# A change to a kernel

A Trainium2 kernel in raw Bass. Each change is traced through the code before it is run; then its result is given, and at the end why.

## The inputs

The reference program's inputs, by name, type and shape:

~~~text
L0_attn_x: float32 [1, 1024, 256]
L0_attn_w_qkv: float32 [256, 768]
L0_attn_w_g: float32 [256, 256]
L0_attn_w_proj: float32 [256, 256]
L0_attn_gn_weight: float32 [256]
L0_attn_gn_bias: float32 [256]
L0_ffn_gate_w: float32 [256, 768]
L0_ffn_up_w: float32 [256, 768]
L0_ffn_down_w: float32 [768, 256]
L0_ffn_gate_scale: float32 [768]
L0_ffn_up_scale: float32 [768]
L0_ffn_down_scale: float32 [256]
~~~

## The kernel

This version passes the check below. Parts that the changes do not touch are left out, as marked.

~~~python
from contextlib import ExitStack
import numpy as np
import concourse.bass as bass
from concourse import mybir
F32, F32R, F16, U32 = mybir.dt.float32, mybir.dt.float32r, mybir.dt.float16, mybir.dt.uint32
ALU = mybir.AluOpType
ACT = mybir.ActivationFunctionType
AX = mybir.AxisListType
P = 128
T, C, I = 1024, 256, 768
H, D = 16, 16
NT = T // P
KC = C // P
NI = I // P
TH = 4
GT = TH * P
NG = NT // TH
HG = 4
EPS = 1e-5
EXP_BITS, HALF_BIT = 0x7F800000, 0x00400000
GRID = 2.0 ** -20
GRID_MIN = 1.5 * 2.0 ** -6
W_SCALE = 144.0
CUTS = [0, 128, 384, 768]
PIECES = [(m, a, b) for a, b in zip(CUTS, CUTS[1:]) for m in ("gate", "up")] + [("down", 0, 3), ("down", 3, 6)]
SUB_ON_POOL = [0, 1, 2, 3, 4, 6]
def subs(n):
    on_pool = sum(q < n for q in SUB_ON_POOL)
    return n - on_pool, on_pool
PRODUCTS = ([(g, i) for g in range(NG) for i in range(3)] + [(g, i) for g in range(NG) for i in range(3, NI)]
            + [(g, i) for g in range(NG, 2 * NG) for i in range(NI)])
PIECES_NEEDED = [2, 4, 4, 6, 6, 6]
REST_ON_POOL = [0, 1, 2, 6, 8, 11]
FUSE_SLOTS = 4
SG_SLOTS = 4
WARM_UP = 5
def rests(n):
    on_pool = sum(j < n for j in REST_ON_POOL)
    return n - on_pool, on_pool
def products_until(g, i):
    return PRODUCTS.index((g, i)) + 1
def rotation_table():
    f = np.float32
    dim_scale = (np.arange(0, C, 2, dtype=f) + f(0.4 * C)) / f(1.4 * C)
    pos = np.arange(T, dtype=f)
    scale = dim_scale[None, :] ** (pos[:, None] / f(512.0))
    inv_freq = f(1.0) / f(10000.0) ** (np.arange(0, C, 2, dtype=f) / f(C))
    angle = pos[:, None] * inv_freq[None, :]
    cos = (np.cos(angle) * scale).astype(np.float64)
    sin = (np.sin(angle) * scale).astype(np.float64)
    head = np.arange(C // 2) * 2 // D
    log_gamma = np.log1p(-(2.0 ** (-5.0 - head)))
    grow = np.exp(pos.astype(np.float64)[:, None] * log_gamma[None, :])
    q, k = grow * D ** -0.5, 1.0 / grow
    return np.concatenate([cos * q, cos * k, sin * q, sin * k], 1).astype(f)
def masks():
    p = np.arange(P)
    return np.concatenate([
        np.eye(P), p[:, None] <= p[None, :], p[:, None] // D == p[None, :] // D,
        (p[:, None] // D) % 2 == np.arange(2)[None, :],
    ], 1).astype(np.float32)
def macaron(nc, x, w_qkv, w_g, w_proj, gn_w, gn_b, gate_w, up_w, down_w, gate_s, up_s, down_s,
            rotation_t, mask_t, out):
    with ExitStack() as ctx:
        def sb(name, shape, dt=F32):
            return ctx.enter_context(nc.sbuf_tensor(name, shape, dt))
        def sem(name):
            return ctx.enter_context(nc.semaphore(name))
        xt = sb("xt", [P, NT, C])
        x1 = sb("x1", [P, NT, C])
        raw = sb("raw", [P, 3 * KC * I])
        grid = sb("grid", [P, 2, KC * 384])
        w16 = sb("w16", [P, 2, KC * 384], F16)
        wr = {m: sb(f"{m}_r", [P, KC * I], F32R) for m in ("gate", "up", "down")}
        wqkv = sb("wqkv", [P, KC, 3 * C])
        wg = sb("wg", [P, KC, C])
        wp = sb("wp", [P, KC, C])
        msk = sb("msk", [P, 3 * P + 2])
        rows = sb("rows", [2 * NI + 2 * KC, P])
        vec = sb("vec", [P, 2 * NI + 2 * KC])
        ds = sb("ds", [P, C])
        neg_half = sb("neg_half", [P, H])
        warm = sb("warm", [P, 1])
        stats = sb("stats", [P, 3 * NT, 6])
        mv = sb("mv", [P, 3 * NT, 2])
        ve = sb("ve", [P, 3 * NT])
        rstd = sb("rstd", [P, 3 * NT])
        h = sb("h", [P, TH, C])
        hh = sb("hh", [P, 2, KC, NG, GT], F32R)
        gact = sb("gact", [P, 2, GT])
        fuse = sb("fuse", [P, FUSE_SLOTS, GT])
        fhi = sb("fhi", [P, NG, NI, GT], F32R)
        flo = sb("flo", [P, NG, NI, GT], F32R)
        yd = sb("yd", [P, 2, C])
        h2 = sb("h2", [P, 2, KC, P])
        rc = sb("rc", [P, 2 * C])
        rs = sb("rs", [P, 2 * C])
        rot = sb("rot", [P, 2, 2 * C])
        qT = sb("qT", [P, KC, P])
        qM = sb("qM", [P, KC, 2, P])
        kT = sb("kT", [P, KC, P])
        v2 = sb("v2", [P, 2, H, 2 * D])
        sc = sb("sc", [P, HG, KC, 2, P])
        kvm = sb("kvm", [P, KC, P])
        state = sb("state", [P, 2, KC, P])
        yT = sb("yT", [P, 2, KC, P])
        gsum = sb("gsum", [P, H])
        gd = sb("gd", [P, 2, C])
        gsq = sb("gsq", [P, C])
        gvar = sb("gvar", [P, H])
        gve = sb("gve", [P, H])
        grstd = sb("grstd", [P, 2, H])
        gn = sb("gn", [P, C])
        sg = sb("sg", [P, SG_SLOTS, KC, P])
        ga = sb("ga", [P, KC, P])
        go = sb("go", [P, KC, P])
        hhi, hlo = hh[:, 0], hh[:, 1]
        raws = {m: raw[:, i * KC * I:(i + 1) * KC * I] for i, m in enumerate(("gate", "up", "down"))}
        rotation = raw[:, 0:NT * 2 * C].rearrange("p (t c) -> p t c", t=NT)
        early = 2 * KC * I // (2 * C)
        ident, causal, own = msk[:, 0:P], msk[:, P:2 * P], msk[:, 2 * P:3 * P]
        gate_col, up_col = vec[:, 0:NI], vec[:, NI:2 * NI]
        gnw_col, gnb_col = vec[:, 2 * NI:2 * NI + KC], vec[:, 2 * NI + KC:2 * NI + 2 * KC]
        v_own = [v2[:, b].rearrange("p (a e) w -> p a (e w)", e=2).rearrange("p a (u w) -> p a u w", w=D)[:, :, 0::3]
                 for b in range(2)]
        def piece(base, q):
            m, a, b = PIECES[q]
            if m == "down":
                return base[:, a * C:b * C].rearrange("p (k n) -> p k n", k=b - a)
            return base.rearrange("p (k n) -> p k n", k=KC)[:, :, a:b]
        def packed(ring, q):
            m, a, b = PIECES[q]
            k, n = (b - a, C) if m == "down" else (KC, b - a)
            return ring[:, q % 2, 0:k * n].rearrange("p (k n) -> p k n", k=k)
        bank = [ctx.enter_context(nc.psum_tensor(f"bank{i}", [P, 512], F32)) for i in range(8)]
        turn = [(bank[0], bank[1])] * 2 + [(bank[1], bank[2]), (bank[5], bank[6])]
        pairs = [[(bank[2], bank[3]), (bank[4], bank[5])], [(bank[1], bank[2]), (bank[3], bank[4])]]
        downs = [bank[6], bank[7]] * TH + [bank[i] for i in (7, 0, 7, 0, 7, 0, 5, 6)]
        b_y, b_kv, b_qk, b_vg = bank[0][:, 0:C], bank[0][:, C:2 * C], bank[1], bank[2]
        b_sc = bank[3:7]
        b_qkT, b_turn = b_sc[0], b_sc[1]
        b_turned_y = [bank[7]] * (NT - 1) + [bank[5]]
# ... lines 143 to 146 left out
        wqkv_in, wg_in, wp_in, early_in, late_in, stored = (
            sem(n) for n in ("wqkv_in", "wg_in", "wp_in", "early_in", "late_in", "stored"))
        exp_done, clip_done, added, sub_dve, sub_pool, half_done, w_ready = (
            sem(n) for n in ("exp_done", "clip_done", "added", "sub_dve", "sub_pool", "half_done", "w_ready"))
        vec_turned, vec_done, ds_done, const_done, v_zero = (
            sem(n) for n in ("vec_turned", "vec_done", "ds_done", "const_done", "v_zero"))
        stats_done, aggr_done, ve_done, rstd_done, h_done, turned = (
            sem(n) for n in ("stats_done", "aggr_done", "ve_done", "rstd_done", "h_done", "turned"))
        hhi_done, hlo_done, gate_done, up_done, silu_done, fuse_done, fhi_done, flo_dve = (
            sem(n) for n in ("hhi_done", "hlo_done", "gate_done", "up_done", "silu_done", "fuse_done",
                             "fhi_done", "flo_dve"))
        flo_pool = sem("flo_pool")
        down_done, yd_done, x1_done, out_done = (sem(n) for n in ("down_done", "yd_done", "x1_done", "out_done"))
        h2_done, qk_done, rc_done, rs_done, rot_done, vg_done, v_done, sg_done = (
            sem(n) for n in ("h2_done", "qk_done", "rc_done", "rs_done", "rot_done", "vg_done", "v_done", "sg_done"))
        qk_turned, qk_copied, qT_copied = (sem(n) for n in ("qk_turned", "qk_copied", "qT_copied"))
        sc_done, sc_masked, y_half, kv_done, kvm_done, state_done = (
            sem(n) for n in ("sc_done", "sc_masked", "y_half", "kv_done", "kvm_done", "state_done"))
        yT_done, y_turned, gsum_done, gd_done, gsq_done, gvar_done, gve_done, grstd_done, gn_done = (
            sem(n) for n in ("yT_done", "y_turned", "gsum_done", "gd_done", "gsq_done", "gvar_done", "gve_done",
                             "grstd_done", "gn_done"))
        gn_turned, ga_done, go_done, proj_done, x2_done = (
            sem(n) for n in ("gn_turned", "ga_done", "go_done", "proj_done", "x2_done"))
        root_groups = ([(g * TH, (g + 1) * TH) for g in range(NG)] + [(n, n + 1) for n in range(NT, 2 * NT)]
                       + [(2 * NT, 2 * NT + TH - 1), (2 * NT + TH - 1, 2 * NT + TH), (2 * NT + TH, 3 * NT - 2),
                          (3 * NT - 2, 3 * NT)])
        def roots_until(n):
            return next(i for i, (a, b) in enumerate(root_groups) if a <= n < b) + 1
        block = ctx.enter_context(nc.Block())
        @block.sync
        def _(sp):
            x_dram = x.rearrange("b (g t p) c -> (b g) p t c", g=NG, p=P)
            out_dram = out.rearrange("b (t p) c -> (b t) p c", p=P)
            w_dram = {"gate": gate_w.rearrange("(k p) n -> p k n", p=P), "up": up_w.rearrange("(k p) n -> p k n", p=P),
                      "down": down_w.rearrange("(k p) n -> p k n", p=P)}
            def load_piece(q):
                m, a, b = PIECES[q]
                src = w_dram[m][:, a:b, :] if m == "down" else w_dram[m][:, :, a:b]
                sp.dma_start(piece(raws[m], q), src).then_inc(raw_in[q], 16)
            load_piece(0)
            sp.dma_start(xt[:, 0:TH, :], x_dram[0]).then_inc(x_in[0], 16)
            load_piece(1)
            load_piece(2)
            sp.dma_start(msk[:, :], mask_t).then_inc(mask_in, 16)
            for src, at, n in ((gate_s, 0, NI), (up_s, NI, NI), (gn_w, 2 * NI, KC), (gn_b, 2 * NI + KC, KC)):
                sp.dma_start(rows[at:at + n, :], src.rearrange("(i p) -> i p", p=P)).then_inc(rows_in, 16)
            sp.dma_start(xt[:, TH:NT, :], x_dram[1]).then_inc(x_in[1], 16)
            for q in range(3, len(PIECES)):
                load_piece(q)
# ... lines 196 to 211 left out
        def _(pool):
            def subtract(q):
                pool.wait_ge(added, q + 1)
                pool.tensor_tensor(packed(grid, q), piece(raws[PIECES[q][0]], q), packed(grid, q),
                                   ALU.subtract).then_inc(sub_pool, 1)
            def roots(i):
                a, b = root_groups[i]
                pool.wait_ge(aggr_done, b)
                pool.tensor_scalar(ve[:, a:b], mv[:, a:b, 1], EPS, None, ALU.add).then_inc(ve_done, 1)
                pool.wait_ge(ve_done, i + 1)
                pool.tensor_tensor(rstd[:, a:b], ve[:, a:b], neg_half[:, 0:b - a], ALU.pow).then_inc(rstd_done, 1)
            def rest_f(j):
                pool.wait_ge(fhi_done, j + 1)
                g, i = PRODUCTS[j]
                pool.tensor_tensor(flo[:, g % NG, i, :], fuse[:, j % FUSE_SLOTS, :], fhi[:, g % NG, i, :].bitcast(F32),
                                   ALU.subtract).then_inc(flo_pool, 1)
            def add_down(t):
                pool.wait_ge(yd_done, t + 1)
                pool.tensor_tensor(x1[:, t, :], yd[:, t % 2, :], xt[:, t, :], ALU.add).then_inc(x1_done, 1)
            def group_roots(c):
                pool.wait_ge(gvar_done, c + 1)
                if c >= 1:
                    pool.wait_ge(grstd_done, c)
                pool.tensor_scalar(gve[:, :], gvar[:, :], 1.0 / D, EPS, ALU.mult, ALU.add).then_inc(gve_done, 1)
                pool.wait_ge(gve_done, c + 1)
                if c >= 2:
                    pool.wait_ge(gn_done, c - 1)
                pool.tensor_tensor(grstd[:, c % 2], gve[:, :], neg_half[:, :], ALU.pow).then_inc(grstd_done, 1)
            def add_state(c):
                pool.wait_ge(kvm_done, c + 1)
                if c >= 2:
                    pool.wait_ge(state_done, c - 1)
                    pool.wait_ge(gn_done, c - 1)
                pool.wait_ge(y_half, KC * c)
                pool.tensor_tensor(state[:, (c + 1) % 2], state[:, c % 2], kvm[:, :, :], ALU.add).then_inc(state_done, 1)
            pool.memset(neg_half[:, :], -0.5).then_inc(const_done, 1)
            pool.memset(v2[:, :, :, :], 0.0).then_inc(v_zero, 1)
# ... lines 249 to 287 left out
        def _(act):
            def to_half(q):
                if q in SUB_ON_POOL:
                    act.wait_ge(sub_pool, subs(q + 1)[1])
                else:
                    act.wait_ge(sub_dve, subs(q + 1)[0])
                if q >= 2:
                    act.wait_ge(w_ready, q - 1)
                nc.scalar.activation(packed(w16, q), packed(grid, q), ACT.Copy,
                                     scale=W_SCALE / GRID).then_inc(half_done, 1)
            def to_weights(q):
                act.wait_ge(half_done, q + 1)
                nc.scalar.activation(piece(wr[PIECES[q][0]][:, :], q), packed(w16, q), ACT.Copy).then_inc(w_ready, 1)
            def split_h(g, k):
                act.wait_ge(turned, (g if g < NG else g + NG) * TH + TH)
                if g >= NG:
                    act.wait_ge(up_done, NG * NI)
                nc.scalar.activation(hhi[:, k, g % NG, :], turn[g][k][:, :], ACT.Copy).then_inc(hhi_done, 1)
            def silu(j):
                if j == 0:
                    act.wait_ge(vec_done, 2)
                act.wait_ge(gate_done, j + 1)
                if j >= 2:
                    act.wait_ge(fuse_done, j - 1)
                i = PRODUCTS[j][1]
                nc.scalar.activation(gact[:, j % 2, :], pairs[j // (NG * NI)][j % 2][0][:, :], ACT.Silu,
                                     scale=gate_col[:, i:i + 1]).then_inc(silu_done, 1)
            def split_f(j):
                act.wait_ge(fuse_done, j + 1)
                if j >= NG * NI:
                    act.wait_ge(down_done, NT)
                g, i = PRODUCTS[j]
                nc.scalar.activation(fhi[:, g % NG, i, :], fuse[:, j % FUSE_SLOTS, :], ACT.Copy).then_inc(fhi_done, 1)
            def copy_h2(c):
                act.wait_ge(turned, NT + c + 1)
                if c >= 2:
                    act.wait_ge(qk_done, c - 1)
                    act.wait_ge(vg_done, c - 1)
                nc.scalar.activation(h2[:, c % 2, :, :], b_turn[:, 0:C].rearrange("p (k t) -> p k t", k=KC),
                                     ACT.Copy).then_inc(h2_done, 1)
            def copy_v(c):
                act.wait_ge(vg_done, c + 1)
                if c == 0:
                    act.wait_ge(v_zero, 1)
                if c >= 2:
                    act.wait_ge(kv_done, c - 1)
                    act.wait_ge(y_half, KC * (c - 1))
                nc.scalar.activation(v_own[c % 2], b_vg[:, 0:C].rearrange("p (a e w) -> p a e w", e=2, w=D),
                                     ACT.Copy).then_inc(v_done, 1)
                if c >= SG_SLOTS:
                    act.wait_ge(go_done, c - SG_SLOTS + 1)
                nc.scalar.activation(sg[:, c % SG_SLOTS, :, :], b_vg[:, C:2 * C].rearrange("p (k t) -> p k t", k=KC),
                                     ACT.Silu).then_inc(sg_done, 1)
            def copy_qk(c):
                act.wait_ge(qk_turned, c + 1)
                if c >= 1:
                    act.wait_ge(sc_done, c)
                q_src, k_src = (b_qkT[:, a:a + C].rearrange("p (k t) -> p k t", k=KC) for a in (0, C))
                nc.scalar.activation(kT[:, :, :], k_src, ACT.Copy)
                for m in range(2):
                    last = nc.scalar.activation(qM[:, :, m, :], q_src, ACT.Copy, scale=msk[:, 3 * P + m:3 * P + m + 1])
                last.then_inc(qk_copied, 1)
                if c >= 1:
                    act.wait_ge(y_half, KC * c)
                nc.scalar.activation(qT[:, :, :], q_src, ACT.Copy).then_inc(qT_copied, 1)
            def copy_y(c):
                act.wait_ge(y_half, KC * (c + 1))
                if c >= 2:
                    act.wait_ge(y_turned, c - 1)
                nc.scalar.activation(yT[:, c % 2, :, :], b_y.rearrange("p (k t) -> p k t", k=KC),
                                     ACT.Copy).then_inc(yT_done, 1)
            def square(c):
                act.wait_ge(gd_done, c + 1)
                if c >= 1:
                    act.wait_ge(gvar_done, c)
                nc.scalar.activation(gsq[:, :], gd[:, c % 2], ACT.Square).then_inc(gsq_done, 1)
            def affine(c):
                act.wait_ge(gn_turned, c + 1)
                if c >= 1:
                    act.wait_ge(go_done, c)
                for k in range(KC):
                    last = nc.scalar.activation(ga[:, k, :], b_gn[c][:, C + k * P:C + (k + 1) * P], ACT.Identity,
                                                scale=gnw_col[:, k:k + 1], bias=gnb_col[:, k:k + 1])
                last.then_inc(ga_done, 1)
            act.wait_ge(const_done, 1)
            nc.scalar.activation(warm[:, :], neg_half[:, 0:1], ACT.Silu)
            to_half(0)
# ... lines 375 to 415 left out
            split_f(11)
            copy_h2(0)
            copy_v(0)
            copy_h2(1)
            copy_qk(0)
            for c in range(NT - 1):
                if c >= 2:
                    square(c - 2)
                copy_v(c + 1)
                if c + 2 < NT:
                    copy_h2(c + 2)
                if c >= 2:
                    affine(c - 2)
                copy_y(c)
                copy_qk(c + 1)
            c, j0 = NT - 1, NG * NI
            square(c - 2)
            split_h(2, 0)
            split_h(2, 1)
            square(c - 1)
            copy_y(c)
            affine(c - 2)
            square(c)
            silu(j0)
            affine(c - 1)
            split_f(j0)
            silu(j0 + 1)
            split_f(j0 + 1)
            affine(c)
            silu(j0 + 2)
            split_f(j0 + 2)
            silu(j0 + 3)
            split_f(j0 + 3)
            silu(j0 + 4)
            split_h(3, 0)
            split_h(3, 1)
            split_f(j0 + 4)
            silu(j0 + 5)
# ... lines 454 to 460 left out
        def _(dve):
            def grid_step(q):
                dve.wait_ge(raw_in[q], 16)
                if q >= 2:
                    dve.wait_ge(half_done, q - 1)
                dve.tensor_scalar(packed(grid, q).bitcast(U32), piece(raws[PIECES[q][0]], q).bitcast(U32),
                                  EXP_BITS, HALF_BIT, ALU.bitwise_and, ALU.bitwise_or).then_inc(exp_done, 1)
            def grid_clip(q):
                dve.wait_ge(exp_done, q + 1)
                dve.tensor_scalar(packed(grid, q), packed(grid, q), GRID_MIN, None, ALU.max).then_inc(clip_done, 1)
            def grid_add(q):
                dve.wait_ge(clip_done, q + 1)
                w = piece(raws[PIECES[q][0]], q)
                dve.scalar_tensor_tensor(out=w, in0=w, scalar=GRID, in1=packed(grid, q),
                                         op0=ALU.mult, op1=ALU.add).then_inc(added, 1)
            def subtract(q):
                dve.wait_ge(added, q + 1)
                dve.tensor_tensor(packed(grid, q), piece(raws[PIECES[q][0]], q), packed(grid, q),
                                  ALU.subtract).then_inc(sub_dve, 1)
            def tile_stats(n):
                if n < NT:
                    dve.wait_ge(x_in[n // TH], 16)
                elif n < 2 * NT:
                    dve.wait_ge(x1_done, n - NT + 1)
                else:
                    dve.wait_ge(x2_done, n - 2 * NT + 1)
                src = xt if n < NT else x1
                dve.bn_stats(stats[:, n, :], src[:, n % NT, :]).then_inc(stats_done, 1)
            def mean_var(n):
                dve.wait_ge(stats_done, n + 1)
                dve.bn_aggr(mv[:, n, :], stats[:, n, :]).then_inc(aggr_done, 1)
            def norm_stats(a, b):
                for n in range(a, b):
                    tile_stats(n)
                for n in range(a, b):
                    mean_var(n)
            def turned_vectors():
                dve.wait_ge(vec_turned, 1)
                dve.tensor_scalar(vec[:, 0:2 * NI], bank[7][:, 0:2 * NI], 1.0 / W_SCALE, None, ALU.mult).then_inc(vec_done, 1)
                dve.tensor_copy(vec[:, 2 * NI:], bank[7][:, 2 * NI:2 * NI + 2 * KC]).then_inc(vec_done, 1)
            def half_scale():
                dve.wait_ge(ds_in, 16)
                dve.tensor_scalar(ds[:, :], ds[:, :], 0.5 / W_SCALE, None, ALU.mult).then_inc(ds_done, 1)
            def norm_tile(n):
                dve.wait_ge(rstd_done, roots_until(n))
                if n >= TH:
                    dve.wait_ge(turned, n - TH + 1)
                src = xt if n < NT else x1
                dve.tensor_scalar(h[:, n % TH, :], src[:, n % NT, :], mv[:, n, 0:1], rstd[:, n:n + 1],
                                  ALU.subtract, ALU.mult).then_inc(h_done, 1)
            def norm(a, b):
                for n in range(a, b):
                    norm_tile(n)
            def rest_h(g, k):
                dve.wait_ge(hhi_done, KC * g + k + 1)
                if g >= NG:
                    dve.wait_ge(up_done, NG * NI)
                dve.tensor_tensor(hlo[:, k, g % NG, :], turn[g][k][:, :], hhi[:, k, g % NG, :].bitcast(F32),
                                  ALU.subtract).then_inc(hlo_done, 1)
            def fuse_up(j):
# ... lines 521 to 531 left out
                dve.scalar_tensor_tensor(out=fuse[:, j % FUSE_SLOTS, :], in0=pairs[j // (NG * NI)][j % 2][1][:, :], scalar=up_col[:, i:i + 1],
                                         in1=gact[:, j % 2, :], op0=ALU.mult, op1=ALU.mult).then_inc(fuse_done, 1)
            def rest_f(j):
                dve.wait_ge(fhi_done, j + 1)
                if j >= NG * NI:
                    dve.wait_ge(down_done, NT)
                g, i = PRODUCTS[j]
                dve.tensor_tensor(flo[:, g % NG, i, :], fuse[:, j % FUSE_SLOTS, :], fhi[:, g % NG, i, :].bitcast(F32),
                                  ALU.subtract).then_inc(flo_dve, 1)
            def scale_down(d):
                dve.wait_ge(down_done, d + 1)
                if d == 0:
                    dve.wait_ge(ds_done, 1)
                if 2 <= d < NT + 2:
                    dve.wait_ge(x1_done, min(d - 1, NT))
                dve.tensor_tensor(yd[:, d % 2, :], downs[d][:, 0:C], ds[:, :], ALU.mult).then_inc(yd_done, 1)
            def add_down(d):
                dve.wait_ge(yd_done, d + 1)
                dve.tensor_tensor(xt[:, d - NT, :], yd[:, d % 2, :], x1[:, d - NT, :], ALU.add).then_inc(out_done, 1)
            def rotate_parts(c):
                dve.wait_ge(qk_done, c + 1)
                if c == 0:
                    dve.wait_ge(early_in, 16)
                if c == early:
                    dve.wait_ge(late_in, 16)
                if c >= 1:
                    dve.wait_ge(rot_done, 2 * c)
                src = b_qk[:, :].rearrange("p (i e) -> p i e", e=2)
                for a, dst, done in ((0, rc, rc_done), (C, rs, rs_done)):
                    dve.tensor_tensor(dst[:, :].rearrange("p (i e) -> p i e", e=2), src,
                                      rotation[:, c, a:a + C].unsqueeze(2).to_broadcast([P, C, 2]), ALU.mult).then_inc(done, 1)
            def rotate(c):
                dve.wait_ge(rc_done, c + 1)
                dve.wait_ge(rs_done, c + 1)
                if c >= 2:
                    dve.wait_ge(kv_done, c - 1)
                    dve.wait_ge(qk_turned, c - 1)
                rc2, rs2 = (t[:, :].rearrange("p (i e) -> p i e", e=2) for t in (rc, rs))
                ro = rot[:, c % 2, :].rearrange("p (i e) -> p i e", e=2)
                dve.tensor_tensor(ro[:, :, 0], rc2[:, :, 0], rs2[:, :, 1], ALU.subtract).then_inc(rot_done, 1)
                dve.tensor_tensor(ro[:, :, 1], rc2[:, :, 1], rs2[:, :, 0], ALU.add).then_inc(rot_done, 1)
            def mask_scores(c, r):
                dve.wait_ge(sc_done, c + 1)
                if c >= 1:
                    dve.wait_ge(y_half, KC * c)
                dve.tensor_tensor(sc[:, r].rearrange("p k m t -> p (k m) t"),
                                  b_sc[r][:, :].rearrange("p (g t) -> p g t", t=P),
                                  causal.unsqueeze(1).to_broadcast([P, 2 * KC, P]), ALU.mult).then_inc(sc_masked, 1)
            def mask_kv(c):
                dve.wait_ge(kv_done, c + 1)
                if c >= 2:
                    dve.wait_ge(state_done, c - 1)
                dst = kvm[:, :, :] if c else state[:, 1]
                dve.tensor_tensor(dst, b_kv.rearrange("p (k d) -> p k d", k=KC),
                                  own.unsqueeze(1).to_broadcast([P, KC, P]), ALU.mult).then_inc(kvm_done, 1)
            def per_head(t):
                return t.rearrange("p (h d) -> p h d", h=H)
            def group_mean(c):
                dve.wait_ge(y_turned, c + 1)
                if c >= 1:
                    dve.wait_ge(gd_done, c)
                dve.tensor_reduce(gsum[:, :], per_head(b_turned_y[c][:, 0:C]), AX.X, ALU.add).then_inc(gsum_done, 1)
                dve.wait_ge(gsum_done, c + 1)
                if c >= 2:
                    dve.wait_ge(gn_done, c - 1)
                dve.scalar_tensor_tensor(out=per_head(gd[:, c % 2]), in0=gsum[:, :].unsqueeze(2).to_broadcast([P, H, D]),
                                         scalar=-1.0 / D, in1=per_head(b_turned_y[c][:, 0:C]),
                                         op0=ALU.mult, op1=ALU.add).then_inc(gd_done, 1)
            def group_var(c):
                dve.wait_ge(gsq_done, c + 1)
                if c >= 1:
                    dve.wait_ge(gve_done, c)
                dve.tensor_reduce(gvar[:, :], per_head(gsq[:, :]), AX.X, ALU.add).then_inc(gvar_done, 1)
            def group_norm(c):
                dve.wait_ge(grstd_done, c + 1)
                if c >= 1:
                    dve.wait_ge(gn_turned, c)
                dve.tensor_tensor(per_head(gn[:, :]), per_head(gd[:, c % 2]),
                                  grstd[:, c % 2].unsqueeze(2).to_broadcast([P, H, D]), ALU.mult).then_inc(gn_done, 1)
            def gated(c):
                dve.wait_ge(ga_done, c + 1)
                dve.wait_ge(sg_done, c + 1)
                if c >= 1:
                    dve.wait_ge(proj_done, c)
                dve.tensor_tensor(go[:, :, :], ga[:, :, :], sg[:, c % SG_SLOTS, :, :], ALU.mult).then_inc(go_done, 1)
            def add_proj(c):
                dve.wait_ge(proj_done, c + 1)
                dve.tensor_tensor(x1[:, c, :], b_gn[c][:, C:2 * C], x1[:, c, :], ALU.add).then_inc(x2_done, 1)
            grid_step(0)
            grid_clip(0)
# ... lines 622 to 708 left out
            for c in range(NT - 1):
# ... lines 710 to 715 left out
                if c >= 3:
                    add_proj(c - 3)
                if c >= 2:
                    group_norm(c - 2)
                if c == NT - 2:
                    norm_stats(2 * NT + TH - 1, 2 * NT + TH)
                rotate(c + 1)
                if c + 3 < NT:
                    norm_stats(NT + c + 3, NT + c + 4)
                elif c == NT - 3:
                    norm_stats(2 * NT, 2 * NT + TH - 1)
                else:
                    norm_tile(2 * NT + TH - 1)
                if c >= 2:
                    gated(c - 2)
                if c >= 1:
                    group_mean(c - 1)
                if c + 3 < NT:
                    norm_tile(NT + c + 3)
                elif c == NT - 3:
                    norm(2 * NT, 2 * NT + TH - 1)
            c, j0 = NT - 1, NG * NI
            group_mean(c - 1)
            group_var(c - 2)
            for r in range(HG):
                mask_scores(c, r)
            group_var(c - 1)
            add_proj(c - 3)
            rest_h(2, 0)
            group_norm(c - 2)
            rest_h(2, 1)
            group_mean(c)
            gated(c - 2)
            group_norm(c - 1)
            group_var(c)
            fuse_up(j0)
            gated(c - 1)
            add_proj(c - 2)
            rest_f(j0)
            fuse_up(j0 + 1)
            group_norm(c)
            add_proj(c - 1)
            norm_stats(2 * NT + TH, 2 * NT + TH + 2)
            gated(c)
            rest_f(j0 + 1)
            fuse_up(j0 + 2)
            add_proj(c)
            norm_stats(3 * NT - 2, 3 * NT)
            norm(2 * NT + TH, 3 * NT - 2)
            fuse_up(j0 + 3)
            rest_f(j0 + 2)
# ... lines 767 to 788 left out
        def _(pe):
            def keep_busy(n):
                for _ in range(n):
                    pe.matmul(bank[6][:, 0:C], zeros[:, 0:P], zeros[:, 0:C], start=True, stop=True)
            def turn_h(g):
# ... lines 794 to 799 left out
                if g == 3:
                    pe.wait_ge(gd_done, NT)
                    pe.wait_ge(x2_done, NT - 1)
                for t in range(TH):
# ... lines 804 to 806 left out
                    for k in range(KC):
                        mm = pe.transpose(turn[g][k][:, t * P:(t + 1) * P], h[:, (n0 + t) % TH, k * P:(k + 1) * P], ident)
                    mm.then_inc(turned, 1)
            def gate_up(j, parts=("gate", "up")):
                g, i = PRODUCTS[j]
                if g < NG:
                    pe.wait_ge(w_ready, PIECES_NEEDED[i])
                if i == 0:
                    pe.wait_ge(hhi_done, KC * (g + 1))
                if j >= 2:
                    pe.wait_ge(silu_done, j - 1)
                    pe.wait_ge(fuse_done, j - 1)
                if j == NG * NI:
                    pe.wait_ge(hlo_done, KC * (NG + 1))
                elif j == NG * NI + 1:
                    pe.wait_ge(sc_masked, HG * NT)
                for m in parts:
                    dst = pairs[g // NG][j % 2][m == "up"]
                    for half in (hhi, hlo):
                        if half is hlo:
                            if j == 0 and m == "gate":
                                keep_busy(4)
                            pe.wait_ge(hlo_done, KC * (g + 1))
                        for k in range(KC):
                            mm = pe.matmul(dst[:, :], wr[m][:, k * I + i * P:k * I + (i + 1) * P], half[:, k, g % NG, :],
                                           start=(k == 0 and half is hhi), stop=(k == KC - 1 and half is hlo))
                    mm.then_inc(gate_done if m == "gate" else up_done, 1)
            def down(d, first=0, last=NI):
                g, t = divmod(d, TH)
                n = products_until(g, last - 1)
                pe.wait_ge(flo_dve, rests(n)[0])
                pe.wait_ge(flo_pool, rests(n)[1])
                if d == 0:
                    pe.wait_ge(w_ready, len(PIECES) - 1 if last <= NI // 2 else len(PIECES))
                if first == 0:
                    if d == 1:
                        pe.wait_ge(vec_done, 2)
                    elif 2 <= d < NT or NT + 2 <= d < NT + 6:
                        pe.wait_ge(yd_done, d - 1)
                    elif d == NT:
                        pe.wait_ge(gd_done, NT - 1)
                        pe.wait_ge(x2_done, NT - 2)
                    elif d == NT + 1:
                        pe.wait_ge(x2_done, NT)
                    elif d >= NT + 6:
                        pe.wait_ge(hlo_done, 2 * NG * KC)
                for i in range(first, last):
                    for half in (fhi, flo):
                        mm = pe.matmul(downs[d][:, 0:C], half[:, g % NG, i, t * P:(t + 1) * P],
                                       wr["down"][:, i * C:(i + 1) * C],
                                       start=(i == 0 and half is fhi), stop=(i == NI - 1 and half is flo))
                if last == NI:
                    mm.then_inc(down_done, 1)
            def turn_h2(c):
                pe.wait_ge(h_done, NT + c + 1)
                if c == 0:
                    pe.wait_ge(silu_done, NG * NI)
                elif c == 1:
                    pe.wait_ge(h2_done, 1)
                else:
                    pe.wait_ge(sc_masked, HG * (c - 2) + 2)
                for k in range(KC):
                    mm = pe.transpose(b_turn[:, k * P:(k + 1) * P], h[:, (NT + c) % TH, k * P:(k + 1) * P], ident)
                mm.then_inc(turned, 1)
            def project_qk(c):
                pe.wait_ge(h2_done, c + 1)
                if c == 0:
                    pe.wait_ge(wqkv_in, 16)
                    pe.wait_ge(hlo_done, KC * NG)
                else:
                    pe.wait_ge(rc_done, c)
                    pe.wait_ge(rs_done, c)
                for k in range(KC):
                    mm = pe.matmul(b_qk[:, :], h2[:, c % 2, k, :], wqkv[:, k, 0:2 * C], start=(k == 0), stop=(k == KC - 1))
                mm.then_inc(qk_done, 1)
            def project_vg(c):
                if c == 0:
# ... lines 884 to 889 left out
                for m in range(KC):
                    for k in range(KC):
                        mm = pe.matmul(b_vg[:, C + m * P:C + (m + 1) * P], wg[:, k, m * P:(m + 1) * P],
                                       h2[:, c % 2, k, :], start=(k == 0), stop=(k == KC - 1))
                mm.then_inc(vg_done, 1)
            def turn_qk(c):
                pe.wait_ge(rot_done, 2 * (c + 1))
                if c == 0:
                    pe.wait_ge(fuse_done, NG * NI)
                else:
                    pe.wait_ge(sc_masked, HG * (c - 1) + 1)
                for a in range(2 * KC):
                    mm = pe.transpose(b_qkT[:, a * P:(a + 1) * P], rot[:, c % 2, a * P:(a + 1) * P], ident)
                mm.then_inc(qk_turned, 1)
            def scores(c):
                pe.wait_ge(qk_copied, c + 1)
# ... lines 906 to 912 left out
                for k in range(KC):
                    for r in range(HG):
                        at = slice(r * 2 * D, (r + 1) * 2 * D)
                        mm = pe.matmul(b_sc[r][:, k * C:(k + 1) * C], kT[at, k, :],
                                       qM[at, k].rearrange("p m t -> p (m t)"), start=True, stop=True)
                mm.then_inc(sc_done, 1)
            def values(c, k):
                if k == 0:
# ... lines 921 to 923 left out
                    if c >= 1:
                        pe.wait_ge(yT_done, c)
                        pe.wait_ge(qT_copied, c + 1)
                    if c >= 2:
                        pe.wait_ge(state_done, c - 1)
                if c >= 1:
                    pe.matmul(b_y[:, k * P:(k + 1) * P], state[:, c % 2, k, :], qT[:, k, :], start=True, stop=False,
                              skip_group_check=True)
                for r in range(HG):
                    pe.wait_ge(sc_masked, c * HG + r + 1)
                    for m in range(2):
                        hd = (k * HG + r) * 2 + m
                        mm = pe.matmul(b_y[r * 2 * D:(r + 1) * 2 * D, k * P:(k + 1) * P], v2[:, c % 2, hd, :],
                                       sc[:, r, k, m, :], start=(c == 0 and m == 0), stop=(m == 1), skip_group_check=True)
                mm.then_inc(y_half, 1)
            def update_state(c):
                pe.wait_ge(rot_done, 2 * (c + 1))
                pe.wait_ge(v_done, c + 1)
                if c == 0:
                    pe.wait_ge(hlo_done, KC * NG)
                else:
                    pe.wait_ge(yT_done, c)
                    pe.wait_ge(kvm_done, c)
                for k in range(KC):
                    mm = pe.matmul(b_kv[:, k * P:(k + 1) * P], rot[:, c % 2, C + k * P:C + (k + 1) * P],
                                   v_own[c % 2][:, 4 * k:4 * k + 4], start=True, stop=True)
                mm.then_inc(kv_done, 1)
            def turn_y(c):
                pe.wait_ge(yT_done, c + 1)
                if c == 0:
                    pe.wait_ge(yd_done, NT)
                elif c == NT - 1:
                    pe.wait_ge(sc_masked, HG * NT)
                elif c == NT - 2:
                    pe.wait_ge(gd_done, c)
                    pe.wait_ge(ga_done, c - 1)
                    pe.wait_ge(x2_done, c - 2)
                else:
                    pe.wait_ge(ga_done, c)
                    if c >= 2:
                        pe.wait_ge(x2_done, c - 1)
                for k in range(KC):
                    mm = pe.transpose(b_turned_y[c][:, k * P:(k + 1) * P], yT[:, c % 2, k, :], ident)
                mm.then_inc(y_turned, 1)
            def turn_gn(c):
                pe.wait_ge(gn_done, c + 1)
                if c == NT - 1:
                    pe.wait_ge(yT_done, NT)
                elif c == NT - 2:
                    pe.wait_ge(sc_masked, HG * NT)
                elif c >= 1:
                    pe.wait_ge(x2_done, c)
                pe.wait_ge(gd_done, NT - 1 if c >= NT - 3 else c + 1)
                for k in range(KC):
                    mm = pe.transpose(b_gn[c][:, C + k * P:C + (k + 1) * P], gn[:, k * P:(k + 1) * P], ident)
                mm.then_inc(gn_turned, 1)
            def project_out(c):
                pe.wait_ge(go_done, c + 1)
                if c == 0:
                    pe.wait_ge(wp_in, 16)
                pe.wait_ge(gd_done, NT - 1 if c >= NT - 4 else c + 2)
                pe.wait_ge(ga_done, c + 1)
                for k in range(KC):
                    mm = pe.matmul(b_gn[c][:, C:2 * C], go[:, k, :], wp[:, k, :], start=(k == 0), stop=(k == KC - 1))
                mm.then_inc(proj_done, 1)
            pe.wait_ge(v_zero, 1)
            zeros = v2[:, 0].rearrange("p h w -> p (h w)")
# ... lines 991 to 993 left out
            pe.wait_ge(rows_in, 16 * 4)
            pe.transpose(bank[7][:, 0:2 * NI + 2 * KC], rows[:, :], ident[0:2 * NI + 2 * KC, 0:2 * NI + 2 * KC]).then_inc(vec_turned, 1)
            keep_busy(2)
            turn_h(0)
# ... lines 998 to 1057 left out
            gate_up(j0 + 2)
            project_out(c)
            gate_up(j0 + 3)
            gate_up(j0 + 4)
            turn_h(3)
            gate_up(j0 + 5)
            down(NT, 0, NI - 2)
            gate_up(j0 + NI)
            down(NT, NI - 2)
            down(NT + 1)
            gate_up(j0 + NI + 1)
            down(NT + 2)
            down(NT + 3)
            for j in range(j0 + NI + 2, j0 + 2 * NI):
                gate_up(j)
            for d in range(NT + TH, 2 * NT - 1):
                down(d, 0, NI - 2)
            for d in range(NT + TH, 2 * NT - 1):
                down(d, NI - 2)
            down(2 * NT - 1)
_INS = ["L0_attn_x", "L0_attn_w_qkv", "L0_attn_w_g", "L0_attn_w_proj", "L0_attn_gn_weight", "L0_attn_gn_bias",
        "L0_ffn_gate_w", "L0_ffn_up_w", "L0_ffn_down_w", "L0_ffn_gate_scale", "L0_ffn_up_scale", "L0_ffn_down_scale"]
def kernel(**inputs):
    import concourse.bacc as bacc
    from concourse.bass_utils import run_bass_kernel_spmd
    nc = bacc.Bacc("TRN2", target_bir_lowering=False, num_devices=1)
    given = {name: np.ascontiguousarray(inputs[name]) for name in _INS}
    given |= {"rotation": rotation_table(), "masks": masks()}
    arrays, args = {}, []
    for name, a in given.items():
        arrays[f"in_{name}"] = a
        args.append(nc.dram_tensor(f"in_{name}", a.shape, mybir.dt.from_np(a.dtype), kind="ExternalInput").ap())
    out = nc.dram_tensor("out", (1, T, C), F32, kind="ExternalOutput").ap()
    macaron(nc, *args, out)
    r = run_bass_kernel_spmd(nc, [arrays], core_ids=[0])
    return np.asarray(r.results[0]["out"])
~~~

## The check

Each version is built for the chip and then run in the instruction-level simulator with its race detector on. The run must end, and the outputs must be finite and agree with the reference within bounds. A version can fail by a data race, a semaphore race, a deadlock, NaN or inf, wrong values, a read of memory that it has not written, or a refusal by the build. The simulator fills memory that was never written with NaN and refuses most reads of bytes that still belong to an earlier tile. The race detector takes semaphore waits and drains, with what follows from them, as order. Queue order serves between TensorE's matmuls and transposes, except in the row-tile case below; on another engine it does not order a compute instruction's write after an earlier compute instruction's read, whatever the distance. It also counts as data races, when nothing orders them, two engines on one PSUM bank and 32-partition quadrant, reads included; two matmuls from different row tiles of one tiling mode into one bank and quadrant; and two Pool instructions in which different Q7 cores both read or both write the same 16 partitions, the cores being counted from each operand's start partition. A wait on an engine's compute instruction covers its earlier compute instructions. Most reads of SBUF or PSUM bytes last written under another tensor's name are refused, padding included.

## Change 1, to the kernel above

~~~diff
--- before.py
+++ after.py
@@ -489,6 +489,9 @@
             def mean_var(n):
                 dve.wait_ge(stats_done, n + 1)
                 dve.bn_aggr(mv[:, n, :], stats[:, n, :]).then_inc(aggr_done, 1)
+                if n == 0:
+                    dve.wait_ge(aggr_done, 1)
+                    dve.tensor_scalar(gsq[:, 0:1], mv[:, 0:1, 1], EPS, None, ALU.add).then_inc(state_done, 1)
             def norm_stats(a, b):
                 for n in range(a, b):
                     tile_stats(n)
~~~

### Trace

1. There is one hunk, in `mean_var`. At `n == 0` DVE waits `aggr_done >= 1`, then a `tensor_scalar` adds EPS to `mv[:, 0:1, 1]` ([128, 1]), writes `gsq[:, 0:1]`, and increments `state_done` by 1. No shape, bank or allocation changes.

2. Is the new operand legal? Source and destination are F32 in SBUF, both start at partition 0, and the form matches Pool's `ve[:, a:b], mv[:, a:b, 1], EPS, None, ALU.add`. The Trainium skill's VectorE page says the DRAIN does not make a same-engine read after write safe. Here `dve.wait_ge(aggr_done, 1)` names the `bn_aggr` that wrote the bytes, so the read is ordered.

3. Does the write to `gsq` meet ACT? `square(0)` writes all of `gsq` after `act.wait_ge(gd_done, 1)`. `gd_done` is raised by DVE's `group_mean(0)`, long after tile 0's statistics, so that wait covers the new instruction. `group_var` reads `gsq` after `gsq_done`. The column is overwritten before any use, so this closes.

4. Next is the count. In the printed lines `state_done` was raised only by Pool's `add_state(c)`: `state[:, (c + 1) % 2]` from `state[:, c % 2]` and `kvm`. For c = 0 `mask_kv` writes `state[:, 1]` directly, so the first addition is `add_state(1)`, writing `state[:, 0]`; the waits `state_done >= c - 1` agree. The values were 1 after `add_state(1)`, 2 after `add_state(2)`, 6 after `add_state(6)`. The new increment makes the value 1 during the first statistics, 2 after `add_state(1)`, 7 after `add_state(6)`.

5. First trip in PE: `values(2, 0)` has `pe.wait_ge(state_done, c - 1)`, that is 1, and then a matmul reads `state[:, 0, 0, :]`. That 1 is already there, so the wait says nothing about `add_state(1)`. Middle trip: `values(4)` wants 3, now reached after `add_state(2)`, while it reads `state[:, 0]` written by `add_state(3)`. Last trip: `values(7)` wants 6, reached after `add_state(5)`, while it reads `state[:, 1]` written by `add_state(6)`. Each wait is one addition short.

6. Does another printed wait order PE's read? `yT_done >= 2` comes from ACT's `copy_y(1)`, after `values(1)`. `qT_copied >= 3` comes from `copy_qk(2)`, fed by `rotate(2)`. Neither names `add_state(1)`. The `sc_masked` waits stand after the state matmul in `values`. A chain through Pool's later `rstd_done` or `grstd_done` could cover an earlier `add_state`, since a wait on an engine's compute instruction covers its earlier compute instructions. Pool's main loop is left out, and so are parts of PE's loop and `values`, so that chain cannot be ruled out for every trip.

7. The other users lose an addition too. `mask_kv(2)` waits `state_done >= 1` before it overwrites `kvm`, which `add_state(1)` reads. `add_state(2)` waits 1 before it reads `state[:, 0]`, which `add_state(1)` writes. Its `gn_done >= 1` may lead back through `group_roots(0)` on Pool, depending on the hidden issue order. `mask_kv` may likewise be covered by `norm_tile(12)`'s `rstd_done`, if those roots follow the addition.

8. Is it a semaphore race? The two sources are DVE and Pool. Pool's first increment stands after `pool.wait_ge(kvm_done, 2)`, raised by a DVE instruction later than the new one. So the DVE increment is always first, and each threshold is met by one fixed increment. The order of increments is settled; what is lost is the producer that the wait was to name.

9. Hang: the value only goes up earlier and all these waits are `wait_ge`, so none is starved. `aggr_done >= 1` follows from the preceding instruction. Finite wrong values would need the early read to win in time; the detector needs only the missing order.

10. Weighing: the `gsq` write itself is harmless. The increment on `state_done` leaves PE's read of `state` one addition behind Pool's write, with DVE's overwrite of `kvm` and Pool's own read behind it. Incidental coverage in the hidden loops would have to hold on every trip for a pass. The forecast is a data race on `state` or `kvm`, ahead of a semaphore race.

Verdict before the run: it fails with a data race (chance of passing: 9 in 100).

### Result

The version failed with a data race.

~~~text
RaceCondition: Single-core race (core 0)
READ(state) without proper synchronization with prior op WRITE(state) which is Pool instruction #67, but this READ is only synchronized with Pool instructions through #66.
Prior Instruction I-241 :  PL TensorTensor wait:S[y_half]>=12 out=[dt.float32@state_set+256:[[512, 128], [1, 256]]] in=[dt.float32@state_set:[[512, 128], [1, 256]], dt.float32@kvm_set:[[256, 128], [1, 256]]] op=AluOpType.add  update:S[state_done]++1
Current Instruction I-2391 :  PE Matmult wait:S[state_done]>=6 out=[dt.float32@bank0_set:[[512, 128], [1, 128]]] in=[dt.float32@qT_set:[[256, 128], [1, 128]], dt.float32@state_set+256:[[512, 128], [1, 128]]] start_tensor_calc=True stop_tensor_calc=False tile_size=(128, 128) tile_position=(0, 0) 
~~~

## Trying a fix

Step 5's last trip: Pool #67, `y_half >= 12`, is `add_state(6)`; PE's I-2391, `state_done >= 6`, reads slot 1 in `values(7, 0)`, ordered only through Pool #66. The repair must remove the extra count at its source, which restores every `state_done` wait together, including `mask_kv` and `add_state`.

~~~diff
--- before.py
+++ after.py
@@ -492,5 +492,5 @@
                 if n == 0:
                     dve.wait_ge(aggr_done, 1)
-                    dve.tensor_scalar(gsq[:, 0:1], mv[:, 0:1, 1], EPS, None, ALU.add).then_inc(state_done, 1)
+                    dve.tensor_scalar(gsq[:, 0:1], mv[:, 0:1, 1], EPS, None, ALU.add)
             def norm_stats(a, b):
                 for n in range(a, b):
~~~

`state_done` again counts only Pool's additions, so 6 names `add_state(6)`. The added instruction and its `aggr_done` wait stay. Its write needs no count of its own: `square(0)` waits on the later DVE increment of `gd_done`, which covers earlier DVE instructions. No bank or allocation changes. The small remaining risk is a left-out early use of `gsq`. Chance of passing: 96 in 100.

The patched version passed the check.

The run confirms that, with the increment gone, the printed check passes; the patched version was not run on a chip. This cures the fault and adds no order: the `tensor_scalar` and its `aggr_done` wait stay. What is given up is the addition's completion signal. No printed line needs it. A reader of `gsq[:, 0:1]` before `square(0)`, on DVE or on another engine, would need a wait that covers the write, directly or through a chain of waits, for example on a semaphore of its own or on a later counted DVE instruction, or, on DVE, an explicit drain between the two. Removing the count is not the only repair, as the try's "must" suggests: raising every `state_done` threshold by one would name the same additions again, but that was not run.

## Why change 1 failed

The deciding rule comes from the code's own count: a `wait_ge` on a counting semaphore names a producer only while the count and the producer's number agree. Before the change, `state_done` at n meant in the printed lines that `add_state(n)` had finished, so `pe.wait_ge(state_done, c - 1)` could be met only by the addition that wrote the slot which `values(c, 0)` reads.

A chip is exposed too: the Trainium skill's architecture page says that engines run in parallel, ordered only through semaphores, and that unsynced access to the same memory is a real hazard. PE could then use the older contents of `state[:, 1]`; whether timing would bring that about is not run.

The trace in hindsight. The forecast of a data race on `state` was right. Step 5 decided it: its last trip is the pair in the message.

The result settles step 6's doubt for that trip: no hidden chain reaches `add_state(6)`. The message names neither an earlier trip nor the pairs of step 7 on `kvm` and Pool's own read. Steps 6 and 7 left those open because they rest on left-out loops. In the patched version these waits have their original thresholds' meaning again. Step 8's dismissal of a semaphore race agrees with the report, and step 3's finding that the `gsq` write is harmless agrees with the passing run, which keeps that write.

To carry over. When a change adds an increment to an existing counting semaphore, recount which instruction each threshold on it now stands for, on every engine that waits, through to the last trip.
